# Attention step pipeline: shorter PE/DVE lag, per-edge terms and broadcast constants held in PSUM

A Trainium2 kernel in raw Bass, reviewed for correctness before it was run.

## The reference

~~~python
import numpy as np
import jax
import jax.numpy as jnp
def _softmax(x, axis=-1):
    return jax.nn.softmax(x, axis=axis)
def _gelu(x):
    return jax.nn.gelu(x, approximate=True)
def _silu(x):
    return jax.nn.silu(x)
def _sigmoid(x):
    return jax.nn.sigmoid(x)
def _layernorm(x, axis=-1, eps=1e-05):
    m = jnp.mean(x, axis=axis, keepdims=True)
    v = jnp.var(x, axis=axis, keepdims=True)
    return (x - m) / jnp.sqrt(v + eps)
def _scatter_add(tgt, idx, src, axis=0):
    return tgt.at[idx].add(src)
def _segment_sum(src, seg, n):
    return jax.ops.segment_sum(src, seg, n)
kernel_name = 'mk_gnn_preln_d2_gnn_r8_45853c'
def setup_inputs(seed: int=0):
    np.random.seed(seed)
    _w = jnp.asarray
    def _rec_inputs():
        import jax
        import jax.numpy as jnp
        _gk = jax.random.key(seed)
        x = -0.0005121 + 1.001 * jax.random.normal(jax.random.fold_in(_gk, 1), (6250, 64), jnp.float32)
        src = jax.random.randint(jax.random.fold_in(_gk, 2), (200000,), 0, 6250, jnp.int32)
        dst = jnp.minimum((6250 * jax.random.uniform(jax.random.fold_in(_gk, 3), (200000,)) ** 2.0).astype(jnp.int32), 49999)
        _o = jnp.argsort(dst, stable=True)
        src = src[_o]
        dst = dst[_o]
        edge_attr_64 = -8.16379e-05 + 0.999858 * jax.random.normal(jax.random.fold_in(_gk, 12), (200000, 64), jnp.float32)
        return (x, src, dst, edge_attr_64)
    x, src, dst, edge_attr_64 = _rec_inputs()
    def _L0_gnn_setup():
        import jax, jax.numpy as jnp
        import numpy as np
        N = 6250
        E = 100000
        DIN = 64
        DEMB = 64
        H = 4
        DH = DEMB // H
        DFFN = DIN
        SLOPE = 0.2
        key = jax.random.key(seed)
        ks = jax.random.split(key, 9)
        s = 0.05
        return {'node_attr': jax.random.normal(ks[0], (N, DIN), jnp.float32), 'edge_index': jax.random.randint(ks[1], (E, 2), 0, N, dtype=jnp.int32), 'Wl': jax.random.normal(ks[2], (DEMB, DIN), jnp.float32) * s, 'Wr': jax.random.normal(ks[3], (DEMB, DIN), jnp.float32) * s, 'att': jax.random.normal(ks[4], (1, H, DH), jnp.float32) * s, 'W1': jax.random.normal(ks[5], (DFFN, DEMB + DIN), jnp.float32) * s, 'b1': jnp.zeros((DFFN,), jnp.float32), 'W2': jax.random.normal(ks[6], (DEMB, DFFN), jnp.float32) * s, 'b2': jnp.zeros((DEMB,), jnp.float32)}
    _L0_gnn_all = _L0_gnn_setup()
    _L0_gnn_in = {k: v for k, v in _L0_gnn_all.items() if k in ('Wl', 'Wr', 'att', 'W1', 'b1', 'W2', 'b2')}
    del _L0_gnn_all
    def _L1_gnn_setup():
        import jax, jax.numpy as jnp
        import numpy as np
        N_NODES = 12500
        N_EDGES = 200000
        EMB = 64
        BN_EPS = 1e-05
        key = jax.random.key(seed)
        ks = jax.random.split(key, 8)
        node_feats = jax.random.normal(ks[0], (N_NODES, EMB), dtype=jnp.float32)
        edge_feats = jax.random.normal(ks[1], (N_EDGES, EMB), dtype=jnp.float32)
        src = jax.random.randint(ks[2], (N_EDGES,), 0, N_NODES, dtype=jnp.int32)
        dst = jax.random.randint(ks[3], (N_EDGES,), 0, N_NODES, dtype=jnp.int32)
        lim1 = 1.0 / np.sqrt(EMB)
        lim2 = 1.0 / np.sqrt(2 * EMB)
        W1 = jax.random.uniform(ks[4], (EMB, 2 * EMB), minval=-lim1, maxval=lim1, dtype=jnp.float32)
        b1 = jax.random.uniform(ks[5], (2 * EMB,), minval=-lim1, maxval=lim1, dtype=jnp.float32)
        W2 = jax.random.uniform(ks[6], (2 * EMB, EMB), minval=-lim2, maxval=lim2, dtype=jnp.float32)
        b2 = jax.random.uniform(ks[7], (EMB,), minval=-lim2, maxval=lim2, dtype=jnp.float32)
        bn_gamma = jnp.ones((EMB,), dtype=jnp.float32)
        bn_beta = jnp.zeros((EMB,), dtype=jnp.float32)
        return {'node_feats': node_feats, 'edge_feats': edge_feats, 'src': src, 'dst': dst, 'W1': W1, 'b1': b1, 'W2': W2, 'b2': b2, 'bn_gamma': bn_gamma, 'bn_beta': bn_beta}
    _L1_gnn_all = _L1_gnn_setup()
    _L1_gnn_in = {k: v for k, v in _L1_gnn_all.items() if k in ('W1', 'b1', 'W2', 'b2', 'bn_gamma', 'bn_beta')}
    del _L1_gnn_all
    return {'x': x, 'src': src, 'dst': dst, 'edge_attr_64': edge_attr_64, 'L0_gnn_Wl': _L0_gnn_in['Wl'], 'L0_gnn_Wr': _L0_gnn_in['Wr'], 'L0_gnn_att': _L0_gnn_in['att'], 'L0_gnn_W1': _L0_gnn_in['W1'], 'L0_gnn_b1': _L0_gnn_in['b1'], 'L0_gnn_W2': _L0_gnn_in['W2'], 'L0_gnn_b2': _L0_gnn_in['b2'], 'L1_gnn_W1': _L1_gnn_in['W1'], 'L1_gnn_b1': _L1_gnn_in['b1'], 'L1_gnn_W2': _L1_gnn_in['W2'], 'L1_gnn_b2': _L1_gnn_in['b2'], 'L1_gnn_bn_gamma': _L1_gnn_in['bn_gamma'], 'L1_gnn_bn_beta': _L1_gnn_in['bn_beta']}
def reference(x, src, dst, edge_attr_64, L0_gnn_Wl, L0_gnn_Wr, L0_gnn_att, L0_gnn_W1, L0_gnn_b1, L0_gnn_W2, L0_gnn_b2, L1_gnn_W1, L1_gnn_b1, L1_gnn_W2, L1_gnn_b2, L1_gnn_bn_gamma, L1_gnn_bn_beta):
    import jax
    import jax.numpy as jnp
    def _L0_gnn_ref(node_attr, edge_index, Wl, Wr, att, W1, b1, W2, b2):
        import jax, jax.numpy as jnp
        import numpy as np
        N = 6250
        E = 100000
        DIN = 64
        DEMB = 64
        H = 4
        DH = DEMB // H
        DFFN = DIN
        SLOPE = 0.2
        ngl = (node_attr @ Wl.T).reshape(N, H, DH)
        ngr = (node_attr @ Wr.T).reshape(N, H, DH)
        idx = jnp.concatenate([edge_index, edge_index[:, ::-1]], axis=0)
        src, dst = (idx[:, 0], idx[:, 1])
        gl = ngl[src]
        gr = ngr[dst]
        score = (att * jax.nn.leaky_relu(gl + gr, SLOPE)).sum(-1)
        m = jax.ops.segment_max(score, src, num_segments=N)
        ex = jnp.exp(score - m[src])
        denom = jax.ops.segment_sum(ex, src, num_segments=N)
        alpha = ex / (denom[src] + 1e-16)
        out = jax.ops.segment_sum(gr * alpha[:, :, None], src, num_segments=N)
        out = out.reshape(N, H * DH)
        h = jnp.concatenate([out, node_attr], axis=1)
        h = jax.nn.gelu(h @ W1.T + b1, approximate=False)
        return h @ W2.T + b2
    def _L1_gnn_ref(node_feats, edge_feats, src, dst, W1, b1, W2, b2, bn_gamma, bn_beta):
        import jax, jax.numpy as jnp
        import numpy as np
        N_NODES = 12500
        N_EDGES = 200000
        EMB = 64
        BN_EPS = 1e-05
        n_nodes = node_feats.shape[0]
        msg = node_feats[src] + edge_feats
        agg = jax.ops.segment_sum(msg, dst, num_segments=n_nodes)
        h = jax.nn.relu(agg @ W1 + b1) @ W2 + b2
        mean = jnp.mean(h, axis=0)
        var = jnp.mean(jnp.square(h - mean), axis=0)
        h = (h - mean) * jax.lax.rsqrt(var + BN_EPS) * bn_gamma + bn_beta
        return h
    edge_index_t = jnp.stack([src, dst], axis=1)
    h = jnp.maximum(_layernorm(x, axis=-1), 0.0)
    x = x + _L0_gnn_ref(h, edge_index_t, L0_gnn_Wl, L0_gnn_Wr, L0_gnn_att, L0_gnn_W1, L0_gnn_b1, L0_gnn_W2, L0_gnn_b2)
    h = jnp.maximum(_layernorm(x, axis=-1), 0.0)
    x = x + _L1_gnn_ref(h, edge_attr_64, src, dst, L1_gnn_W1, L1_gnn_b1, L1_gnn_W2, L1_gnn_b2, L1_gnn_bn_gamma, L1_gnn_bn_beta)
    return x
_drawn_inputs = setup_inputs
def setup_inputs(seed=0):
    import zlib
    import numpy as np
    out = dict(_drawn_inputs(seed))
    spreads = {'L0_gnn_b1': (0.0, 0.1),
     'L0_gnn_b2': (0.0, 0.1),
     'L1_gnn_bn_gamma': (1.0, 0.2),
     'L1_gnn_bn_beta': (0.0, 0.1)}
    factors = {'L0_gnn_Wl': 64.0,
     'L0_gnn_Wr': 2.783,
     'L0_gnn_att': 34.984,
     'L1_gnn_b1': 8.0,
     'L1_gnn_b2': 64.0}
    for name, (base, spread) in spreads.items():
        noise = np.random.default_rng([zlib.crc32(name.encode()), seed]).standard_normal(out[name].shape)
        drawn = base * np.exp(spread * noise) if base else spread * noise
        out[name] = jnp.asarray(drawn.astype(out[name].dtype))
    for name, factor in factors.items():
        out[name] = (out[name] * factor).astype(out[name].dtype)
    return out
~~~

## The kernel before

This version passed the check below.

Parts that the change does not touch are left out, as marked.

~~~python
from contextlib import ExitStack
import numpy as np
import concourse.bass as bass
from concourse import mybir
F32 = mybir.dt.float32
BF16 = mybir.dt.bfloat16
I32 = mybir.dt.int32
ALU = mybir.AluOpType
ACT = mybir.ActivationFunctionType
AX = mybir.AxisListType
P = 128
N, E, D = 6250, 200000, 64
HEADS = 4
DH = D // HEADS
SLOPE = 0.2
LN_EPS = 1e-5
BN_EPS = 1e-5
BLOCKS = -(-N // P)
LAST = N - (BLOCKS - 1) * P
EDGE_TILES = 8
EDGE_GROUP = EDGE_TILES * P
EDGE_GROUPS = -(-E // EDGE_GROUP)
FULL_EDGES = (EDGE_GROUPS - 1) * EDGE_GROUP
TAIL_PARTS = (E - FULL_EDGES) // EDGE_TILES
EDGE_COLS = EDGE_GROUPS * EDGE_TILES
FULL_COLS = EDGE_COLS - EDGE_TILES
GROUP_TILES = 4
GROUP = GROUP_TILES * P
LOG_P, LOG_ROW = 7, 12
ROW = 1 << LOG_ROW
SORT_LOG = LOG_P + LOG_ROW
NODE_BITS = 13
NODE_MASK = (1 << NODE_BITS) - 1
KEY_BIT = 1 << (2 * NODE_BITS + 1)
NO_KEY = float(np.array([KEY_BIT | ((1 << 2 * NODE_BITS) - 1)], np.int32).view(np.float32)[0])
CHUNKS = 13
CHUNK_ROWS = 32
GROUPS = 832
assert GROUPS * GROUP >= 2 * E + BLOCKS * (GROUP - 1) and GROUPS * GROUP <= 1 << SORT_LOG
TILES = GROUPS * GROUP_TILES
CHUNK_GROUPS = GROUPS // CHUNKS
CHUNK_TILES = TILES // CHUNKS
ROW_TILES = CHUNK_TILES // CHUNK_ROWS
SCAN = ROW_TILES * P
STEP_GROUPS = 2
STEP_TILES = STEP_GROUPS * GROUP_TILES
STEP = STEP_TILES * P
STEPS = GROUPS // STEP_GROUPS
CHUNK_STEPS = STEPS // CHUNKS
GATHER_SLOTS = 8
LAG = 4
PAD = GATHER_SLOTS * STEP_TILES
SORTED_STEPS = (1 << SORT_LOG) // STEP
FAR = 8192.0
BIG = 1e30
ACCW = DH + 1
SHIFT = 16384
def at_least(eng, sem, value):
    if isinstance(value, int) and value <= 0:
        return
    eng.wait_ge(sem, value)
def load_blocks(eng, tile, dram, sem):
    full = (BLOCKS - 1) * P
    eng.dma_start(tile[:, 0:BLOCKS - 1, :], dram[0:full, :].rearrange("(b p) f -> p b f", p=P)).then_inc(sem, 16)
    eng.dma_start(tile[0:LAST, BLOCKS - 1, :], dram[full:N, :]).then_inc(sem, 16)
def store_blocks(eng, dram, tile, sem):
# ... lines 67 to 78 left out
def layernorm_steps(m, chain, dve, x, h, square, s_var, s_std, turn):
    chain.link(nc_reduce(dve, m.mean[:, :], x[:, :, :]))
    chain.link(dve.tensor_scalar(m.mean[:, :], m.mean[:, :], 1.0 / D, None, ALU.mult))
    spread = m.mean[:, :].unsqueeze(2).to_broadcast([P, BLOCKS, D])
    chain.link(dve.tensor_tensor(h[:, :, :], x[:, :, :], spread, ALU.subtract))
    chain.link(dve.tensor_tensor(square[:, :, :], h[:, :, :], h[:, :, :], ALU.mult))
    chain.link(nc_reduce(dve, m.var[:, :], square[:, :, :]))
# ... lines 86 to 90 left out
    chain.link(dve.tensor_scalar(m.mean[:, :], m.mean[:, :], -0.5, 1.5, ALU.mult, ALU.add))
    chain.link(dve.tensor_tensor(m.rstd[:, :], m.rstd[:, :], m.mean[:, :], ALU.mult))
    spread = m.rstd[:, :].unsqueeze(2).to_broadcast([P, BLOCKS, D])
    return dve.scalar_tensor_tensor(h[:, :, :], h[:, :, :], 0.0, spread, ALU.max, ALU.mult)
def nc_reduce(dve, out, in_, op=ALU.add):
    return dve.tensor_reduce(out, in_, AX.X, op)
def build(nc, t, out, stop=None):
    with ExitStack() as whole:
        m = Memory()
        m.nc, m.t, m.out = nc, t, out
        def sb(name, shape, dt, ctx=whole):
            return ctx.enter_context(nc.sbuf_tensor(name, shape, dt))
        def sem(name):
            return whole.enter_context(nc.semaphore(name))
        m.sb, m.sem = sb, sem
        m.bank = [whole.enter_context(nc.psum_tensor(f"bank{i}", [P, 512], F32)) for i in range(8)]
        m.gr_table = nc.dram_tensor("gr_table", (N, D), F32).ap()
        m.h2_table = nc.dram_tensor("h2_table", (N, D), F32).ap()
        m.gl_table = nc.dram_tensor("gl_table", (BLOCKS, P, D), F32).ap()
        m.gr_rows = nc.dram_tensor("gr_rows", (STEPS, P, STEP_TILES * D), F32).ap()
        m.place_rows = nc.dram_tensor("place_rows", (SORTED_STEPS, STEP), BF16).ap()
        m.pen_rows = nc.dram_tensor("pen_rows", (SORTED_STEPS, SCAN), BF16).ap()
        m.h = sb("h_sb", [P, BLOCKS, D], F32)
        m.src = sb("src_sb", [P, EDGE_COLS], I32)
        m.dst = sb("dst_sb", [P, EDGE_COLS], I32)
        m.ident = sb("ident", [P, P], F32)
        m.ident_bf = sb("ident_bf", [P, P], BF16)
        m.ones = sb("ones", [P, P], F32)
        m.iota_row = sb("iota_row", [P, P], F32)
        m.iota_node = sb("iota_node", [P, BLOCKS], F32)
        m.att = sb("att_sb", [P, D], F32)
        m.w1t_out = sb("w1t_out", [D, D], F32)
        m.w1t_h = sb("w1t_h", [D, D], F32)
# ... lines 124 to 132 left out
        m.rstd = sb("rstd", [P, BLOCKS], F32)
        m.blk_i = sb("blk_i", [1, GROUPS + (LAG + 2) * STEP_GROUPS], I32)
        m.blk_f = sb("blk_f", [1, GROUPS], F32)
        m.step_of = sb("step_of", [1, EDGE_GROUPS + 1], I32)
        m.first_of = sb("first_of", [1, EDGE_GROUPS], I32)
        m.shift = sb("shift", [1, EDGE_GROUPS], I32)
        m.acc = sb("acc", [P, BLOCKS, 3, HEADS * ACCW], F32)
        layer0, keys_ctx = (whole.enter_context(ExitStack()) for _ in range(2))
        m.place = sb("place", [P, TILES + PAD], F32, layer0)
        m.row_of = sb("row_of", [P, TILES + PAD], I32, layer0)
# ... lines 143 to 145 left out
        if stop == "prepare":
            return m
        with ExitStack() as ctx:
            final = sort(m, ctx)
        if stop == "sort":
            return m
        with ExitStack() as ctx:
            decode(m, ctx, final)
        keys_ctx.close()
        if stop == "decode":
            return m
        with ExitStack() as ctx:
            attention(m, ctx)
        layer0.close()
        if stop == "attention":
            return m
        m.x = sb("x_sb", [P, BLOCKS, D], F32)
        m.agg = sb("agg", [P, BLOCKS, D], F32)
# ... lines 164 to 167 left out
        if stop == "nodes0":
            return m
        with ExitStack() as ctx:
            messages(m, ctx)
        with ExitStack() as ctx:
            message_nodes(m, ctx)
        return m
def prepare(m, ctx):
    nc, t, sb, sem, bank = m.nc, m.t, m.sb, m.sem, m.bank
# ... lines 177 to 198 left out
    past = sb("past", [BLOCKS, GROUPS], F32, ctx)
    ordinal = sb("ordinal", [P, GROUP_TILES], F32, ctx)
    pad_key = sb("pad_key", [P, BLOCKS], I32, ctx)
    unused = sb("unused", [P, BLOCKS, GROUP_TILES], I32, ctx)
    junk, junk_act = (m.keys[1][:, i * ROW // 2:(i + 1) * ROW // 2].bitcast(BF16)[:, 0:2 * EDGE_COLS] for i in range(2))
    s_init = sem("s_init")
# ... lines 205 to 223 left out
    VECTOR_COUNTS = 28
    with nc.Block() as block:
# ... lines 226 to 240 left out
        def _(act):
            for dram, tile in (
                (t["L0_gnn_Wl"], w_l0[:, 0, :]), (t["L0_gnn_Wr"], w_l0[:, 1, :]),
                (t["L0_gnn_W1"], w1_l0[:, :]), (t["L0_gnn_W2"], w2_l0[:, :]),
                (t["L0_gnn_att"].rearrange("a h d -> a (h d)").to_broadcast([P, D]), m.att[:, :]),
                (t["L0_gnn_b1"].unsqueeze(1), m.b1_l0[:, :]),
                (t["L0_gnn_b2"].unsqueeze(0).to_broadcast([P, D]), m.b2_l0[:, :]),
# ... lines 248 to 256 left out
            for r, (b, n) in enumerate(rounds):
                act.wait_ge(s_ht_ps, r + 1)
                if r >= 2:
                    act.wait_ge(s_lr_ps, r - 1)
                nc.scalar.copy(ht[r % 2][:, 0:n * P], bank[r % 2][0:D, 0:n * P]).then_inc(s_ht, 1)
                act.wait_ge(s_lr_ps, r + 1)
                terms = bank[2 + r % 2][:, 0:n * P].rearrange("p (b w f) -> p b w f", w=2, f=D)
                nc.scalar.copy(gl[:, b:b + n, :], terms[:, :, 0, :])
                nc.scalar.copy(gr[:, b:b + n, :], terms[:, :, 1, :]).then_inc(s_lr, 1)
            act.wait_ge(s_src_f, 1)
            for b in range(VECTOR_COUNTS, BLOCKS):
# ... lines 268 to 411 left out
def sort(m, ctx):
# ... lines 413 to 422 left out
    HALF = ROW // 2
# ... lines 424 to 426 left out
    with nc.Block() as block:
# ... lines 428 to 512 left out
        def _(act):
            for n in range(turns):
                for k in range(2 * banks):
                    act.wait_ge(s_tr, n * 2 * banks + k + 1)
                    nc.scalar.copy(m.keys[1 - held[n]][:, 512 * k:512 * (k + 1)], bank[k][:, :]).then_inc(s_moved, 1)
    return m.sorted_in
def decode(m, ctx, final):
    nc, sb, sem, bank = m.nc, m.sb, m.sem, m.bank
# ... lines 521 to 537 left out
    def tile_view(tile, k):
        return tile[:, 0:TILES].rearrange("p (r j) -> p j r", j=squares)[:, 4 * k:4 * k + 4, :]
    with nc.Block() as block:
        @block.sync
# ... lines 542 to 557 left out
        def _(act):
            for k in range(8):
                act.wait_ge(s_tr, k + 1)
                squares4 = bank[k][:, :].rearrange("p (j r) -> p j r", j=4)[:, :, 0:rows]
                nc.scalar.copy(tile_view(key_t, k), squares4).then_inc(s_moved, 1)
        @block.vector
        def _(dve):
# ... lines 565 to 590 left out
def attention(m, ctx):
    nc, sb, sem, bank = m.nc, m.sb, m.sem, m.bank
    U = GATHER_SLOTS
    V = 4
    outer = CHUNK_STEPS // U
    SW = STEP_TILES * D
    PAIRS = STEP_TILES * HEADS
    rows = [sb(f"rows{k}", [P, STEP_TILES, D], F32, ctx) for k in range(U)]
    rows2 = [sb(f"rows_again{k}", [P, STEP_TILES, D], F32, ctx) for k in range(V)]
    stage = [sb(f"stage{k}", [P, STEP_TILES], I32, ctx) for k in range(U)]
    place_b = [sb(f"place_b{k}", [P, STEP], BF16, ctx) for k in range(V)]
    hot_t = [sb(f"hot_t{k}", [P, STEP], F32, ctx) for k in range(LAG)]
    gl_s = [sb(f"gl_step{k}", [P, STEP_GROUPS, D], F32, ctx) for k in range(U)]
    hot2 = [sb(f"hot_sum{k}", [P, STEP_TILES, P], BF16, ctx) for k in range(LAG)]
    fore = sb("fore", [P, SCAN], F32, ctx)
    z, leaky = (fore[:, i * SW:(i + 1) * SW].rearrange("p (g f) -> p g f", f=D) for i in range(2))
    wide = sb("wide", [P, SW + STEP_TILES * HEADS * ACCW], F32, ctx)
    top = wide[:, 0:SCAN]
    weighed = wide[:, 0:SW].rearrange("p (g f) -> p g f", f=D)
    rest = wide[:, SW:].rearrange("p (g w) -> p g w", g=STEP_TILES)
    terms = sb("terms", [P, PAIRS, ACCW], F32, ctx)
    parts = [sb(f"parts{k}", [P, STEP_TILES, 3, HEADS * ACCW], BF16, ctx) for k in range(LAG)]
    scores = sb("scores", [P, CHUNK_TILES, HEADS], F32, ctx)
    weights = sb("weights", [P, CHUNK_TILES, HEADS], F32, ctx)
    score_s = sb("score_s", [P, SCAN], F32, ctx)
    pen_s = sb("pen_s", [P, SCAN + 1], BF16, ctx)
    edge_cols = sb("edge_cols", [P, 4], F32, ctx)
    init = sb("init", [P, 2], F32, ctx)
    least = sb("least", [1, HEADS, CHUNK_ROWS + 1], F32, ctx)
    latest = sb("latest", [1, HEADS, CHUNK_ROWS + 1], F32, ctx)
    ahead = sb("ahead", [1, HEADS, CHUNK_ROWS + 1], F32, ctx)
    link = sb("link", [1, HEADS, CHUNK_ROWS], F32, ctx)
    back = sb("back", [1, HEADS, CHUNK_ROWS], F32, ctx)
    inits = sb("inits", [1, 2, P], F32, ctx)
    same = sb("same", [1, HEADS], F32, ctx)
    newer = sb("newer", [1, HEADS], F32, ctx)
# ... lines 627 to 638 left out
    s_hot = sem("s_hot")
    s_hi, s_rest, s_mid, s_parts = sem("s_hi"), sem("s_rest"), sem("s_mid"), sem("s_parts")
    s_step = sem("s_step")
    s_z, s_leaky, s_weighed = sem("s_z"), sem("s_leaky"), sem("s_weighed")
    s_score = sem("s_score")
    s_dve_wait = sem("s_dve_wait")
    s_terms = sem("s_terms")
    s_acc = sem("s_acc")
    s_chain = sem("s_att_dve")
# ... lines 648 to 657 left out
    SCAN_LINKS = 24
    HALF = ROW_TILES // 2
    class Part:
        def __init__(self, c):
            known = isinstance(c, int)
            self.c = c
            self.score = not known or c < CHUNKS
            self.sum = not known or c >= 1
    def loop(eng, part, body):
        body(part, part.c * outer, True)
        with eng.Fori(part.c * outer + 1, part.c * outer + outer) as j:
            body(part, j, False)
    def walk(eng, turn):
        for c in range(2):
            turn(Part(c))
        with eng.Fori(2, CHUNKS) as c:
            turn(Part(c))
        turn(Part(CHUNKS))
    def sums_of(slot, i):
        return bank[4 + slot][:, i * 3 * HEADS * ACCW:(i + 1) * 3 * HEADS * ACCW]
    terms_by_tile = terms[:, :, :].rearrange("p (g h) w -> p g (h w)", h=HEADS)
    def place_loads(j, k):
        return (j * (U // V) + k // V + 1) * 16
    with nc.Block() as block:
        @block.gpsimd
        def _(pool):
            def body(j):
                for k in range(U):
                    q = U * j + k
                    at_least(pool, s_store[k], j * 16)
                    at_least(pool, s_z, q - U + 1)
                    pool.wait_ge(s_staged, q + 1)
                    pool.sem_inc(s_pool, 1)
                    for g in range(STEP_TILES):
                        pool.indirect_dma_start(rows[k][:, g, :], None, m.gr_table[:, :],
                                                bass.IndirectOffsetOnAxis(stage[k][:, g:g + 1], 0)).then_inc(s_gath[k], 16)
# ... lines 694 to 697 left out
        def _(sp):
            def load_place(q, slot):
                at_least(sp, s_hot, q - V + 1)
                sp.dma_start(place_b[slot][:, :], m.place_rows[bass.ds(q, 1), :].to_broadcast([P, STEP])
                             ).then_inc(s_place[slot], 16)
            def load_left(q, slot):
                for i in range(STEP_GROUPS):
                    blk = sp.value_load(m.blk_i[0:1, bass.ds(q * STEP_GROUPS + i, 1)], min_val=0, max_val=BLOCKS - 1)
                    sp.dma_start(gl_s[slot][:, i, :], m.gl_table[bass.ds(blk, 1), :, :].rearrange("b p f -> p (b f)")
                                 ).then_inc(s_gl[slot], 16)
            def body(part, j, first):
                for k in range(U):
                    q, r = U * j + k, U * j + k - CHUNK_STEPS
                    if part.sum:
                        at_least(sp, s_terms, r - V + 1)
                        sp.dma_start(rows2[k % V][:, :, :].rearrange("p g f -> p (g f)"),
                                     m.gr_rows[bass.ds(r, 1), :, :].rearrange("q p f -> p (q f)")
                                     ).then_inc(s_load[k % V], 16)
                    if part.score:
                        load_place(q + LAG + 2, (k + LAG + 2) % V)
                        load_left(q + LAG + 2, (k + LAG + 2) % U)
                        sp.wait_ge(s_gath[k], (j + 1) * 16 * STEP_TILES)
                        sp.dma_start(m.gr_rows[bass.ds(q, 1), :, :].rearrange("q p f -> p (q f)"),
                                     rows[k][:, :, :].rearrange("p g f -> p (g f)")).then_inc(s_store[k], 16)
            for q in range(LAG + 2):
                load_place(q, q % V)
                load_left(q, q)
            def turn(part):
                loop(sp, part, body)
                if part.score:
                    for k in range(U):
                        sp.wait_ge(s_store[k], (part.c * outer + outer) * 16)
                    sp.sem_inc(s_sp, 1)
            walk(sp, turn)
            for q in range(STEPS + LAG + 2 - V, STEPS + LAG + 2):
                sp.wait_ge(s_place[q % V], (q // V + 1) * 16)
                sp.wait_ge(s_gl[q % U], (q // U + 1) * 16 * STEP_GROUPS)
        @block.tensor
        def _(pe):
            def left(slot, loads):
                pe.wait_ge(s_gl[slot], loads * 16 * STEP_GROUPS)
                for g in range(STEP_TILES):
                    last = pe.matmul(bank[slot % LAG][:, g * D:(g + 1) * D], hot_t[slot % LAG][:, g * P:(g + 1) * P],
                                     gl_s[slot][:, g // GROUP_TILES, :], start=True, stop=True)
                return last
            def scatter(slot):
                for g in range(STEP_TILES):
                    last = pe.matmul(sums_of(slot, g // GROUP_TILES), hot2[slot][:, g, :],
                                     parts[slot][:, g, :, :].rearrange("p w f -> p (w f)"),
                                     start=g % GROUP_TILES == 0, stop=g % GROUP_TILES == GROUP_TILES - 1)
                return last
            def body(part, j, first):
                for k in range(U):
# ... lines 751 to 753 left out
                    else:
                        pe.wait_ge(s_hot, q + LAG + 1)
                    if part.score:
                        last = left((k + LAG) % U, j + (k + LAG) // U + 1)
                    if part.sum:
                        last = scatter(k % LAG)
                    last.then_inc(s_step, 1)
            def scan(part):
# ... lines 762 to 765 left out
                for g in range(ROW_TILES):
                    last = pe.transpose(bank[6 + g // HALF][:, g % HALF * P:(g % HALF + 1) * P], top[:, g * P:(g + 1) * P],
                                        m.ident[:, :])
                last.then_inc(s_scores_ps, 1)
# ... lines 770 to 787 left out
                last.then_inc(s_back_ps, 1)
            for q in range(LAG):
                pe.wait_ge(s_hot, q + 1)
                left(q, 1).then_inc(s_step, 1)
            def turn(part):
                loop(pe, part, body)
                if part.score:
                    scan(part)
            walk(pe, turn)
        def half_of_weights(i):
            return (weights[:, :, :].rearrange("p (r g) h -> p g h r", g=ROW_TILES)[:, i * HALF:(i + 1) * HALF],
                    bank[6 + i][:, :].rearrange("p (g h r) -> p g h r", g=HALF, h=HEADS))
        @block.scalar
        def _(act):
            def load_pens(c):
                for h in range(HEADS):
                    act.dma_start(pen_s[h * CHUNK_ROWS:(h + 1) * CHUNK_ROWS, 0:SCAN],
                                  m.pen_rows[bass.ds(c * CHUNK_ROWS, CHUNK_ROWS), :]).then_inc(s_pens, 16)
            load_pens(0)
            def body(part, j, first):
                if not part.sum:
                    return
                for k in range(U):
                    r = U * j + k - CHUNK_STEPS
                    act.wait_ge(s_terms, r + 1)
                    nc.scalar.copy(parts[k % LAG][:, :, 0, :], terms_by_tile).then_inc(s_hi, 1)
                    act.wait_ge(s_rest, r + 1)
                    nc.scalar.copy(parts[k % LAG][:, :, 1, :], rest[:, :, :]).then_inc(s_mid, 1)
            def turn(part):
                c = part.c
                if part.sum:
                    loop(act, part, body)
                if not part.score:
                    return
                act.wait_ge(s_score, (c + 1) * CHUNK_STEPS)
                nc.scalar.copy(top[:, :].rearrange("p (g h r) -> p g h r", g=ROW_TILES, h=HEADS),
                               scores[:, :, :].rearrange("p (r g) h -> p g h r", g=ROW_TILES)
                               ).then_inc(s_sorted, 1)
                act.wait_ge(s_scores_ps, c + 1)
                nc.scalar.copy(score_s[:, 0:HALF * P], bank[6][:, :]).then_inc(s_score_s, 1)
                if part.sum:
                    act.wait_ge(s_again_arg, c)
                    nc.scalar.activation(again[:, 0:HEADS], again[:, 0:HEADS], ACT.Exp).then_inc(s_again, 1)
                act.wait_ge(s_arg, c + 1)
                nc.scalar.activation(score_s[:, :], score_s[:, :], ACT.Exp).then_inc(s_exp, 1)
                if not isinstance(c, int) or c + 1 < CHUNKS:
                    load_pens(c + 1)
                act.wait_ge(s_back_ps, c + 1)
                out, in_ = half_of_weights(0)
                nc.scalar.copy(out, in_).then_inc(s_weights_act, 1)
            walk(act, turn)
            act.wait_ge(s_pens, (CHUNKS + 1) * 16 * HEADS)
        @block.vector
        def _(dve):
            chain = Chain(dve, s_chain)
            att = m.att[:, :].unsqueeze(1).to_broadcast([P, STEP_TILES, D])
            places = m.iota_row[:, :].unsqueeze(1).to_broadcast([P, STEP_TILES, P])
            def hot_of(q, slot, place_slot, loads):
                dve.wait_ge(s_place[place_slot], loads)
                dve.tensor_scalar(hot_t[slot][:, :], place_b[place_slot][:, :], m.iota_node[:, 0:1], None, ALU.is_equal
                                  ).then_inc(s_hot, 1)
            def stage_of(k, q):
                return dve.tensor_scalar(stage[k][:, :], m.row_of[:, bass.ds(q * STEP_TILES, STEP_TILES)], 0.0, None,
                                         ALU.add)
            def accumulate(r, slot, i):
                blk = dve.value_load(m.blk_i[0:1, bass.ds(r * STEP_GROUPS + i, 1)], min_val=0, max_val=BLOCKS - 1)
                sums = m.acc[:, bass.ds(blk, 1), :, :].rearrange("p b w f -> p (b w f)")
                at_least(dve, s_acc, STEP_GROUPS * r + i)
                dve.tensor_tensor(sums, sums, sums_of(slot, i), ALU.add).then_inc(s_acc, 1)
            def body(part, j, first):
                for k in range(U):
                    q, r = U * j + k, U * j + k - CHUNK_STEPS
                    add = part.sum and not (first and k < LAG)
                    tile = q * STEP_TILES - part.c * CHUNK_TILES
                    if not isinstance(tile, int):
                        tile = nc.s_assert_within(tile, 0, CHUNK_TILES - STEP_TILES, skip_runtime_bounds_check_because=
                                                  "a chunk's steps are its tiles")
                    dve.wait_ge(s_step, q + 1)
                    if part.score:
                        dve.wait_ge(s_gath[k], (j + 1) * 16 * STEP_TILES)
                        dve.tensor_tensor(z[:, :, :], bank[k % LAG][:, 0:SW].rearrange("p (g f) -> p g f", f=D),
                                          rows[k][:, :, :], ALU.add).then_inc(s_z, 1)
                    if part.sum:
                        weight = weights[:, bass.ds(tile, STEP_TILES), :].rearrange("p g h -> p (g h)")
                        dve.wait_ge(s_load[k % V], place_loads(j - outer, k))
                        dve.tensor_tensor(terms[:, :, 0:DH],
                                          rows2[k % V][:, :, :].rearrange("p g (h f) -> p (g h) f", f=DH),
                                          weight.unsqueeze(2).to_broadcast([P, PAIRS, DH]), ALU.mult)
                        dve.tensor_copy(terms[:, :, DH:ACCW], weight.unsqueeze(2)).then_inc(s_terms, 1)
                    if add:
                        accumulate(r - LAG, k % LAG, 0)
                    if part.score:
                        hot_of(q + LAG, k % LAG, (k + LAG) % V, place_loads(j, k + LAG))
                        dve.wait_ge(s_z, q + 1)
                        dve.scalar_tensor_tensor(leaky[:, :, :], z[:, :, :], SLOPE, z[:, :, :], ALU.mult,
                                                 ALU.max).then_inc(s_leaky, 1)
                    if add:
                        accumulate(r - LAG, k % LAG, 1)
                    if part.sum:
                        dve.wait_ge(s_hi, r + 1)
                        dve.tensor_tensor(rest[:, :, :], terms_by_tile, parts[k % LAG][:, :, 0, :], ALU.subtract
                                          ).then_inc(s_rest, 1)
                        at = m.place[:, bass.ds(r * STEP_TILES, STEP_TILES)].unsqueeze(2).to_broadcast([P, STEP_TILES, P])
                        dve.tensor_tensor(hot2[k % LAG][:, :, :], places, at, ALU.is_equal)
                    if part.score:
                        dve.wait_ge(s_leaky, q + 1)
                        dve.tensor_tensor(weighed[:, :, :], leaky[:, :, :], att, ALU.mult).then_inc(s_weighed, 1)
                        at_least(dve, s_gath[(k - 1) % U], (j + (k > 0)) * 16 * STEP_TILES)
                        stage_of((k - 1) % U, q + U - 1).then_inc(s_staged, 1)
                    if part.sum:
                        dve.wait_ge(s_mid, r + 1)
                        dve.tensor_tensor(parts[k % LAG][:, :, 2, :], rest[:, :, :], parts[k % LAG][:, :, 1, :], ALU.subtract
                                          ).then_inc(s_parts, 1)
                    if part.score:
                        dve.wait_ge(s_weighed, q + 1)
                        dve.sem_inc(s_dve_wait, 1)
                        nc_reduce(dve, scores[:, bass.ds(tile, STEP_TILES), :].rearrange("p g h -> p (g h)"),
                                  weighed[:, :, :].rearrange("p g (h f) -> p (g h) f", f=DH)).then_inc(s_score, 1)
            def scan(part):
                c = part.c
                down = slice(None, None, -1)
                dve.wait_ge(s_pens, (c + 1) * 16 * HEADS)
                dve.tensor_copy(edge_cols[:, 0:1], pen_s[:, 0:1])
                nc_reduce(dve, edge_cols[:, 1:2], pen_s[:, 1:SCAN], ALU.min)
                dve.wait_ge(s_scores_ps, c + 1)
                dve.tensor_copy(score_s[:, HALF * P:], bank[7][:, :]).then_inc(s_score_s, 1)
                dve.wait_ge(s_score_s, 2 * (c + 1))
                chain.link(dve.tensor_tensor_scan(fore[:, :], pen_s[:, 0:SCAN], score_s[:, :], -BIG, ALU.add, ALU.max))
                chain.link(dve.tensor_tensor_scan(top[:, down], pen_s[:, 1:SCAN + 1][:, down], score_s[:, down], -BIG,
                                                  ALU.add, ALU.max))
                dve.tensor_copy(edge_cols[:, 2:3], fore[:, SCAN - 1:SCAN])
                dve.tensor_copy(edge_cols[:, 3:4], top[:, 0:1]).then_inc(s_edge, 1)
                edges = bank[6][0:1, :].rearrange("p (v h r) -> p v h r", v=4, h=HEADS)
                first, others, last_fore, first_back = (edges[:, v] for v in range(4))
# ... lines 922 to 936 left out
                if part.sum:
                    chain.link(dve.tensor_tensor(newer[:, :], latest[:, :, 0], back[:, :, 0], ALU.max))
                    chain.link(dve.tensor_tensor(newer[:, :], latest[:, :, 0], newer[:, :], ALU.subtract))
                    chain.link(dve.tensor_copy(again[:, HEADS:HEADS + 1], m.place[0:1, bass.ds(c * CHUNK_TILES, 1)]))
                    dve.tensor_tensor(again[:, 0:HEADS], newer[:, :], same[:, :], ALU.mult).then_inc(s_again_arg, 1)
# ... lines 942 to 947 left out
                if part.sum:
                    chain.link(dve.tensor_copy(again_all[:, :], bank[7][:, 2:3 + HEADS]))
                chain.link(dve.tensor_tensor_scan(fore[:, :], pen_s[:, 0:SCAN], score_s[:, :], init[:, 0:1], ALU.add, ALU.max))
                chain.link(dve.tensor_tensor_scan(top[:, down], pen_s[:, 1:SCAN + 1][:, down], score_s[:, down], init[:, 1:2],
                                                  ALU.add, ALU.max))
                chain.link(dve.tensor_tensor(top[:, :], top[:, :], fore[:, :], ALU.max))
                dve.tensor_tensor(score_s[:, :], score_s[:, :], top[:, :], ALU.subtract).then_inc(s_arg, 1)
                if part.sum:
                    blk = dve.value_load(m.blk_i[0:1, bass.ds(c * CHUNK_GROUPS, 1)], min_val=0, max_val=BLOCKS - 1)
                    chain.link(dve.tensor_scalar(is_node[:, :], m.iota_node[:, 0:1], again_all[:, HEADS:HEADS + 1], None,
                                                 ALU.is_equal))
                    chain.link(dve.tensor_scalar(factor[:, :], again_all[:, 0:HEADS], -1.0, is_node[:, 0:1], ALU.add,
                                                 ALU.mult))
                    chain.link(dve.tensor_scalar(factor[:, :], factor[:, :], 1.0, None, ALU.add))
                    sums = m.acc[:, bass.ds(blk, 1), :, :].rearrange("p b w (h f) -> p (b w) h f", f=ACCW)
                    chain.link(dve.tensor_tensor(sums, sums, factor[:, :].unsqueeze(1).unsqueeze(3).to_broadcast(
                        [P, 3, HEADS, ACCW]), ALU.mult))
                dve.wait_ge(s_back_ps, c + 1)
                out, in_ = half_of_weights(1)
                dve.tensor_copy(out, in_).then_inc(s_weights_dve, 1)
                dve.wait_ge(s_weights_dve, c + 1)
                dve.wait_ge(s_weights_act, c + 1)
            for k in range(U - 1):
                stage_of(k, k).then_inc(s_staged, 1)
            chain.link(dve.memset(m.acc[:, :, :, :], 0.0))
            dve.memset(pen_s[:, SCAN:SCAN + 1], 0.0)
            dve.memset(least[:, :, :], -BIG)
            dve.memset(latest[:, :, :], -BIG)
            dve.memset(link[:, :, :], -BIG)
            chain.link(dve.memset(inits[:, :, :], -BIG))
            for q in range(LAG):
                hot_of(q, q, q % V, (q // V + 1) * 16)
            def turn(part):
                c = part.c
                loop(dve, part, body)
                if part.sum:
                    for i in range(LAG):
                        dve.wait_ge(s_step, c * CHUNK_STEPS + CHUNK_STEPS + i + 1)
                        for g in range(STEP_GROUPS):
                            accumulate((c - 1) * CHUNK_STEPS + CHUNK_STEPS - LAG + i, i, g)
                    dve.wait_ge(s_acc, c * CHUNK_GROUPS)
                if part.score:
                    before = chain.n
                    if not isinstance(c, int):
# ... lines 992 to 996 left out
def attention_nodes(m, ctx):
# ... lines 998 to 1014 left out
    with nc.Block() as block:
# ... lines 1016 to 1065 left out
        def _(act):
            def move(r):
# ... lines 1068 to 1070 left out
                act.wait_ge(s_in_ps, r + 1)
                nc.scalar.copy(mixed_t[r % 2][:, 0:n * P], bank[r % 2][0:D, 0:n * P]).then_inc(s_in, 1)
                nc.scalar.copy(normed_t[r % 2][:, 0:n * P], bank[6 + r % 2][0:D, 0:n * P]).then_inc(s_in, 1)
            def gelu(r):
                n = rounds[r][1]
# ... lines 1076 to 1088 left out
        def _(dve):
            chain = Chain(dve, s_chain)
            by_head = m.acc[:, :, 0, :].rearrange("p b (h w) -> p b h w", w=ACCW)
            dve.memset(m.x[:, BLOCKS - 1, :], 0.0).then_inc(s_preset, 1)
            for w in (2, 1):
                chain.link(dve.tensor_tensor(m.acc[:, :, w - 1, :], m.acc[:, :, w - 1, :], m.acc[:, :, w, :], ALU.add))
            chain.link(dve.tensor_scalar(share[:, :].rearrange("p (b h) -> p b h", h=HEADS), by_head[:, :, :, DH], 1e-16, None,
                                         ALU.add))
            chain.link(dve.reciprocal(share[:, :], share[:, :]))
            dve.tensor_tensor(mixed[:, :, :].rearrange("p b (h f) -> p b h f", f=DH), by_head[:, :, :, 0:DH],
                              share[:, :].rearrange("p (b h) -> p b h", h=HEADS).unsqueeze(3).to_broadcast(
                                  [P, BLOCKS, HEADS, DH]), ALU.mult).then_inc(s_mixed, 1)
            dve.wait_ge(s_x, 32)
            chain.link(dve.tensor_tensor(m.x[:, :, :], m.x[:, :, :],
                                         m.b2_l0[:, :].unsqueeze(1).to_broadcast([P, BLOCKS, D]), ALU.add))
            for r, (b, n) in enumerate(rounds):
                dve.wait_ge(s_out_ps, r + 1)
# ... lines 1106 to 1110 left out
def messages(m, ctx):
    nc, sb, sem, bank = m.nc, m.sb, m.sem, m.bank
    attrs = m.t["edge_attr_64"]
    U = 4
# ... lines 1115 to 1227 left out
def message_nodes(m, ctx):
# ... lines 1229 to 1246 left out
    with nc.Block() as block:
# ... lines 1248 to 1286 left out
        def _(act):
            def move(r):
# ... lines 1289 to 1291 left out
                act.wait_ge(s_in_ps, r + 1)
                nc.scalar.copy(agg_t[r % 2][:, 0:n * P], bank[r % 2][0:D, 0:n * P]).then_inc(s_in, 1)
            def result(r):
                b, n = rounds[r]
# ... lines 1296 to 1345 left out
_INS = ['x', 'src', 'dst', 'edge_attr_64', 'L0_gnn_Wl', 'L0_gnn_Wr', 'L0_gnn_att', 'L0_gnn_W1', 'L0_gnn_b1',
        'L0_gnn_W2', 'L0_gnn_b2', 'L1_gnn_W1', 'L1_gnn_b1', 'L1_gnn_W2', 'L1_gnn_b2', 'L1_gnn_bn_gamma',
        'L1_gnn_bn_beta']
def kernel(**inputs):
# ... lines 1350 to 1353 left out
    for name in _INS:
        a = np.ascontiguousarray(inputs[name])
        arrays[f"in_{name}"] = a
        t[name] = nc.dram_tensor(f"in_{name}", a.shape, mybir.dt.from_np(a.dtype), kind="ExternalInput").ap()
    out = nc.dram_tensor("out_0", (N, D), F32, kind="ExternalOutput").ap()
# ... lines 1359 to 1362 left out
~~~

## The change

The attention loop's lag between TensorE and VectorE drops from four steps to two, so the gathered left terms need only banks 0-1 and the scattered sums only banks 2-3. The freed banks become working space. Banks 6 and 7 are allocated as one two-bank tensor, `pair`, which holds the weighted terms and, in place, the remainder of the three-way bf16 split. The iota row and attention vector are copied once into bank 5. VectorE and ScalarE then read these operands from PSUM rather than SBUF, the SBUF buffers `wide` and `terms` shrink or disappear, and the second accumulate moves ahead of the leaky step.

~~~diff
--- before.py
+++ after.py
@@ -47,9 +47,9 @@
 STEP = STEP_TILES * P
 STEPS = GROUPS // STEP_GROUPS
 CHUNK_STEPS = STEPS // CHUNKS
 GATHER_SLOTS = 8
-LAG = 4
+LAG = 2
 PAD = GATHER_SLOTS * STEP_TILES
 SORTED_STEPS = (1 << SORT_LOG) // STEP
 FAR = 8192.0
 BIG = 1e30
@@ -102,9 +102,11 @@
             return ctx.enter_context(nc.sbuf_tensor(name, shape, dt))
         def sem(name):
             return whole.enter_context(nc.semaphore(name))
         m.sb, m.sem = sb, sem
-        m.bank = [whole.enter_context(nc.psum_tensor(f"bank{i}", [P, 512], F32)) for i in range(8)]
+        m.bank = [whole.enter_context(nc.psum_tensor(f"bank{i}", [P, 512], F32)) for i in range(6)]
+        m.pair = whole.enter_context(nc.psum_tensor("pair", [P, 1024], F32))
+        m.bank += [m.pair[:, 0:512], m.pair[:, 512:1024]]
         m.gr_table = nc.dram_tensor("gr_table", (N, D), F32).ap()
         m.h2_table = nc.dram_tensor("h2_table", (N, D), F32).ap()
         m.gl_table = nc.dram_tensor("gl_table", (BLOCKS, P, D), F32).ap()
         m.gr_rows = nc.dram_tensor("gr_rows", (STEPS, P, STEP_TILES * D), F32).ap()
@@ -603,13 +605,15 @@
     gl_s = [sb(f"gl_step{k}", [P, STEP_GROUPS, D], F32, ctx) for k in range(U)]
     hot2 = [sb(f"hot_sum{k}", [P, STEP_TILES, P], BF16, ctx) for k in range(LAG)]
     fore = sb("fore", [P, SCAN], F32, ctx)
     z, leaky = (fore[:, i * SW:(i + 1) * SW].rearrange("p (g f) -> p g f", f=D) for i in range(2))
-    wide = sb("wide", [P, SW + STEP_TILES * HEADS * ACCW], F32, ctx)
-    top = wide[:, 0:SCAN]
-    weighed = wide[:, 0:SW].rearrange("p (g f) -> p g f", f=D)
-    rest = wide[:, SW:].rearrange("p (g w) -> p g w", g=STEP_TILES)
-    terms = sb("terms", [P, PAIRS, ACCW], F32, ctx)
+    top = sb("top", [P, SCAN], F32, ctx)
+    weighed = top[:, 0:SW].rearrange("p (g f) -> p g f", f=D)
+    TW = GROUP_TILES * HEADS * ACCW
+    terms = m.pair[:, :].rearrange("p (b c) -> p b c", b=STEP_GROUPS)[:, :, 0:TW]
+    terms_by_tile = terms.rearrange("p b (g w) -> p b g w", g=GROUP_TILES)
+    terms_by_pair = terms.rearrange("p b (x w) -> p b x w", w=ACCW)
+    iota_ps, att_ps = bank[5][:, 0:P], bank[5][:, P:P + D]
     parts = [sb(f"parts{k}", [P, STEP_TILES, 3, HEADS * ACCW], BF16, ctx) for k in range(LAG)]
     scores = sb("scores", [P, CHUNK_TILES, HEADS], F32, ctx)
     weights = sb("weights", [P, CHUNK_TILES, HEADS], F32, ctx)
     score_s = sb("score_s", [P, SCAN], F32, ctx)
@@ -673,10 +677,11 @@
         with eng.Fori(2, CHUNKS) as c:
             turn(Part(c))
         turn(Part(CHUNKS))
     def sums_of(slot, i):
-        return bank[4 + slot][:, i * 3 * HEADS * ACCW:(i + 1) * 3 * HEADS * ACCW]
-    terms_by_tile = terms[:, :, :].rearrange("p (g h) w -> p g (h w)", h=HEADS)
+        return bank[2 + slot][:, i * 3 * HEADS * ACCW:(i + 1) * 3 * HEADS * ACCW]
+    def part_of(slot, w):
+        return parts[slot][:, :, w, :].rearrange("p (b g) w -> p b g w", b=STEP_GROUPS)
     def place_loads(j, k):
         return (j * (U // V) + k // V + 1) * 16
     with nc.Block() as block:
         @block.gpsimd
@@ -809,11 +814,11 @@
                     return
                 for k in range(U):
                     r = U * j + k - CHUNK_STEPS
                     act.wait_ge(s_terms, r + 1)
-                    nc.scalar.copy(parts[k % LAG][:, :, 0, :], terms_by_tile).then_inc(s_hi, 1)
+                    nc.scalar.copy(part_of(k % LAG, 0), terms_by_tile).then_inc(s_hi, 1)
                     act.wait_ge(s_rest, r + 1)
-                    nc.scalar.copy(parts[k % LAG][:, :, 1, :], rest[:, :, :]).then_inc(s_mid, 1)
+                    nc.scalar.copy(part_of(k % LAG, 1), terms_by_tile).then_inc(s_mid, 1)
             def turn(part):
                 c = part.c
                 if part.sum:
                     loop(act, part, body)
@@ -839,10 +844,10 @@
             act.wait_ge(s_pens, (CHUNKS + 1) * 16 * HEADS)
         @block.vector
         def _(dve):
             chain = Chain(dve, s_chain)
-            att = m.att[:, :].unsqueeze(1).to_broadcast([P, STEP_TILES, D])
-            places = m.iota_row[:, :].unsqueeze(1).to_broadcast([P, STEP_TILES, P])
+            att = att_ps.unsqueeze(1).to_broadcast([P, STEP_TILES, D])
+            places = iota_ps.unsqueeze(1).to_broadcast([P, STEP_TILES, P])
             def hot_of(q, slot, place_slot, loads):
                 dve.wait_ge(s_place[place_slot], loads)
                 dve.tensor_scalar(hot_t[slot][:, :], place_b[place_slot][:, :], m.iota_node[:, 0:1], None, ALU.is_equal
                                   ).then_inc(s_hot, 1)
@@ -869,24 +874,26 @@
                                           rows[k][:, :, :], ALU.add).then_inc(s_z, 1)
                     if part.sum:
                         weight = weights[:, bass.ds(tile, STEP_TILES), :].rearrange("p g h -> p (g h)")
                         dve.wait_ge(s_load[k % V], place_loads(j - outer, k))
-                        dve.tensor_tensor(terms[:, :, 0:DH],
-                                          rows2[k % V][:, :, :].rearrange("p g (h f) -> p (g h) f", f=DH),
-                                          weight.unsqueeze(2).to_broadcast([P, PAIRS, DH]), ALU.mult)
-                        dve.tensor_copy(terms[:, :, DH:ACCW], weight.unsqueeze(2)).then_inc(s_terms, 1)
+                        weight = weight.rearrange("p (b x) -> p b x", b=STEP_GROUPS).unsqueeze(3)
+                        dve.tensor_tensor(terms_by_pair[:, :, :, 0:DH],
+                                          rows2[k % V][:, :, :].rearrange("p (b g) (h f) -> p b (g h) f", f=DH, b=STEP_GROUPS),
+                                          weight.to_broadcast([P, STEP_GROUPS, PAIRS // STEP_GROUPS, DH]), ALU.mult)
+                        dve.tensor_copy(terms_by_pair[:, :, :, DH:ACCW], weight).then_inc(s_terms, 1)
                     if add:
                         accumulate(r - LAG, k % LAG, 0)
                     if part.score:
                         hot_of(q + LAG, k % LAG, (k + LAG) % V, place_loads(j, k + LAG))
+                    if add:
+                        accumulate(r - LAG, k % LAG, 1)
+                    if part.score:
                         dve.wait_ge(s_z, q + 1)
                         dve.scalar_tensor_tensor(leaky[:, :, :], z[:, :, :], SLOPE, z[:, :, :], ALU.mult,
                                                  ALU.max).then_inc(s_leaky, 1)
-                    if add:
-                        accumulate(r - LAG, k % LAG, 1)
                     if part.sum:
                         dve.wait_ge(s_hi, r + 1)
-                        dve.tensor_tensor(rest[:, :, :], terms_by_tile, parts[k % LAG][:, :, 0, :], ALU.subtract
+                        dve.tensor_tensor(terms_by_tile, terms_by_tile, part_of(k % LAG, 0), ALU.subtract
                                           ).then_inc(s_rest, 1)
                         at = m.place[:, bass.ds(r * STEP_TILES, STEP_TILES)].unsqueeze(2).to_broadcast([P, STEP_TILES, P])
                         dve.tensor_tensor(hot2[k % LAG][:, :, :], places, at, ALU.is_equal)
                     if part.score:
@@ -895,9 +902,9 @@
                         at_least(dve, s_gath[(k - 1) % U], (j + (k > 0)) * 16 * STEP_TILES)
                         stage_of((k - 1) % U, q + U - 1).then_inc(s_staged, 1)
                     if part.sum:
                         dve.wait_ge(s_mid, r + 1)
-                        dve.tensor_tensor(parts[k % LAG][:, :, 2, :], rest[:, :, :], parts[k % LAG][:, :, 1, :], ALU.subtract
+                        dve.tensor_tensor(part_of(k % LAG, 2), terms_by_tile, part_of(k % LAG, 1), ALU.subtract
                                           ).then_inc(s_parts, 1)
                     if part.score:
                         dve.wait_ge(s_weighed, q + 1)
                         dve.sem_inc(s_dve_wait, 1)
@@ -969,8 +976,10 @@
                 dve.wait_ge(s_weights_act, c + 1)
             for k in range(U - 1):
                 stage_of(k, k).then_inc(s_staged, 1)
             chain.link(dve.memset(m.acc[:, :, :, :], 0.0))
+            chain.link(dve.tensor_copy(iota_ps, m.iota_row[:, :]))
+            chain.link(dve.tensor_copy(att_ps, m.att[:, :]))
             dve.memset(pen_s[:, SCAN:SCAN + 1], 0.0)
             dve.memset(least[:, :, :], -BIG)
             dve.memset(latest[:, :, :], -BIG)
             dve.memset(link[:, :, :], -BIG)
~~~

## The check

The check is the build for the chip, then a run in the instruction-level simulator with its race detector on. The run must end, and the outputs must be finite and agree with the reference within bounds. The ways it can end:

A. it passes
B. a data race: two accesses to the same memory (SBUF, PSUM or DRAM) that nothing orders, a PSUM bank conflict among them
C. a semaphore race: a wait that different increments can meet, or an increment or clear that is not ordered with a wait and can change what the wait sees
D. deadlock or hang: instructions wait on each other for ever, whether the build finds the cycle, the simulator stops, or the run times out
E. NaN or inf turns up in an output or on the way
F. wrong values: finite, but they differ from the reference by more than the check allows
G. a read of memory that was never written or still holds another tile's data, or an access out of bounds
H. the build refuses the kernel: no space, an operand or instruction that the hardware rules do not allow, or a check of the builder such as low-precision accumulation
I. the chip stops the program with an error

## The review, before the run

**Pair banks 6/7 in a step (highest risk).** VectorE writes `terms_by_pair`. ScalarE reads after `act.wait_ge(s_terms, r + 1)`. VectorE overwrites in place only after `dve.wait_ge(s_hi, r + 1)`. ScalarE re-reads after `s_rest`, and VectorE takes the last part after `s_mid`.
- While ScalarE reads 6/7, VectorE touches banks 2/3 (accumulate), bank 5 (`places`, `att`) or SBUF. No bank is shared.
- The next step's write follows VectorE's own last read. That same-engine WAR has a passing precedent: old `rest`, and `weighed` after `nc_reduce`.

**Pair against the scan.** TensorE transposes `top` into banks 6/7.
- `top` is filled by ScalarE after `s_score >= (c + 1) * CHUNK_STEPS`. The reduce carrying that increment follows VectorE's last pair read, and ScalarE's pair reads precede its `s_sorted`. The wait at the head of TensorE's scan is not shown, but it must already cover `s_sorted`, because TensorE reads `top`.
- On leaving, VectorE waits `s_back_ps`, `s_weights_dve` and `s_weights_act` before the next chunk writes terms.

**Lag counts.** TensorE issues 2 initial increments, then one per step, so step q gives `s_step` = q+3.
- VectorE's wait for q+1 covers `left(q)` and the scatter of r-2, which is what `accumulate(r - LAG, ...)` reads.
- The final drain waits up to 13*32+32+2 = 450. The total is 2+14*32 = 450.
- 32 and 8 are both divisible by 2, so slots line up across chunks and trips.

**Banks 0-3.**
- `left(q+2)` rewrites bank k%2 after `s_hot` q+3, or after `s_parts` r+1 from step q. Both follow `z(q)`.
- The scatter of r rewrites bank 2+k%2 after `s_parts`, which follows both accumulates of r-2.
- A TensorE step q still running while VectorE is in q+1 uses the opposite bank. VectorE cannot enter q+2 until that step is done.

**SBUF rings of two.** `hot_t`, `hot2` and `parts` are rewritten at step q after `s_step` q+1, so their TensorE readers at r-2 or `left(q)` have finished. ScalarE inherits this through `s_terms`.

**Loads.**
- SP preloads 4 steps and loads q+4 at step q, waiting `s_hot >= q+1`. That frees `place_b` (V=4).
- For `gl_s`, hot q'-4 is produced in VectorE step q'-6, which has seen `left(q'-6)`. Slot reuse needs only `left(q'-8)`.
- Each slot's previous load has been waited for before its semaphore is raised again.
- `blk_i` holds 832+8 = 840 entries and the largest index is 419*2+1 = 839. `place_rows` has 512 rows and 420 are needed.

**Deadlock.** The distance from SP to VectorE/TensorE use is unchanged: the `place_b` and `gl_s` data used at step q is loaded at SP step q-2. TensorE step q waits for VectorE step q, and VectorE step q+1 needs only TensorE step q-1. The moved accumulate has no dependency on `s_z` or `s_leaky`.

**Shapes.** TW = 4*4*17 = 272 columns, which fits in 512. `terms_by_pair` is [P,2,16,17] and `terms_by_tile` is [P,2,4,68]. `part_of` strides are 816, 204, 1. Every value read is written first. Three free dimensions already appear in this kernel's `tensor_tensor` calls.

**Hardware rules.** The Trainium skill's PSUM page allows a VectorE instruction at most one tensor input from PSUM. Each changed instruction has at most one: z, rest, hot2, weighed and the last part all pair PSUM with SBUF. PSUM writes are fp32. The Advanced Engine Details page says one instruction may read several PSUM banks. Six banks plus 4 KiB is exactly 16 KiB.

**Bank 5.** Both copies are chained before use, and only VectorE reads them. The visible scan code uses only banks 6 and 7.

**Chain counts.** Two links are added before the loops. `before = chain.n` suggests the loop base is relative, and the scan's links are unchanged.

**Numerics.** The same fp32 values go through the same operations.

**Least trusted.** The two-bank VectorE writes to `pair`, because no written rule shown covers a write across banks, together with the hidden scan lines, should one of them use bank 5.

A 86%, B 5%, C 1%, D 2%, E 0.5%, F 1.5%, G 1%, H 2.5%, I 0.5%

Forecast: A.

## The result

The version failed with a data race.

~~~text
RaceCondition: Single-core race (core 0)
WRITE(pair) without proper synchronization with prior op READ(pair) which is DVE instruction #1067, but this WRITE is only synchronized with DVE instructions through #1065.
Prior Instruction I-7719 : DVE TensorTensor wait:S[s_mid]>=1 out=[dt.bfloat16@parts0_set+136:[[1632, 128], [204, 8], [1, 68]]] in=[dt.float32@pair_set:[[1024, 128], [512, 2], [1, 272]], dt.bfloat16@parts0_set+68:[[1632, 128], [204, 8], [1, 68]]] op=AluOpType.subtract  update:S[s_parts]++1
Current Instruction I-7727 : DVE TensorTensor wait:S[s_load1]>=16 out=[dt.float32@pair_set:[[1024, 128], [512, 2], [17, 16], [1, 16]]] in=[dt.float32@rows_again1_set:[[512, 128], [1, 512]], dt.float32@weights_set+32:[[1024, 128], [1, 32], [0, 16]]] op=AluOpType.mult 
~~~

## The repair

A later version passed the same check. Against the failing version:

~~~diff
--- before.py
+++ after.py
@@ -870,18 +870,19 @@
                     dve.wait_ge(s_step, q + 1)
                     if part.score:
                         dve.wait_ge(s_gath[k], (j + 1) * 16 * STEP_TILES)
                         dve.tensor_tensor(z[:, :, :], bank[k % LAG][:, 0:SW].rearrange("p (g f) -> p g f", f=D),
                                           rows[k][:, :, :], ALU.add).then_inc(s_z, 1)
                     if part.sum:
                         weight = weights[:, bass.ds(tile, STEP_TILES), :].rearrange("p g h -> p (g h)")
                         dve.wait_ge(s_load[k % V], place_loads(j - outer, k))
                         weight = weight.rearrange("p (b x) -> p b x", b=STEP_GROUPS).unsqueeze(3)
+                        at_least(dve, s_parts, r)
                         dve.tensor_tensor(terms_by_pair[:, :, :, 0:DH],
                                           rows2[k % V][:, :, :].rearrange("p (b g) (h f) -> p b (g h) f", f=DH, b=STEP_GROUPS),
                                           weight.to_broadcast([P, STEP_GROUPS, PAIRS // STEP_GROUPS, DH]), ALU.mult)
                         dve.tensor_copy(terms_by_pair[:, :, :, DH:ACCW], weight).then_inc(s_terms, 1)
                     if add:
                         accumulate(r - LAG, k % LAG, 0)
                     if part.score:
                         hot_of(q + LAG, k % LAG, (k + LAG) % V, place_loads(j, k + LAG))
                     if add:
~~~

## Why

The change makes `terms` and the old `rest` one buffer, the two-bank tensor `pair`. That moves the last VectorE read of the terms to the end of a step:

`dve.tensor_tensor(part_of(k % LAG, 2), terms_by_tile, part_of(k % LAG, 1), ALU.subtract`

The next step overwrites the same bytes with `dve.tensor_tensor(terms_by_pair[:, :, :, 0:DH], ...)`. No wait between the two shows that the subtract has finished.

The operands place the report. The prior instruction waits `s_mid>=1`, so r = 0, and it writes `parts0_set+136`, which is part 2 (2 × 68) of slot 0. The current instruction waits `s_load1>=16`, which is k = 1 with j equal to `outer`, so r = 1. These are the first two sum steps, q = 32 and q = 33.

The waits that VectorE meets between the subtract and the write are these:

- `dve.wait_ge(s_weighed, q + 1)` at q = 32. It proves the `weighed` multiply, which is issued before the subtract.
- `dve.wait_ge(s_step, q + 1)` at q = 33, value 34. TensorE reaches 34 with its 2 initial increments plus steps 0 to 31, all before any sum step.
- `s_gath[1]`. Its gather waits for `s_staged` 34, from VectorE step 26 (staging runs `q + U - 1` ahead), and for `s_z` 26, from step 25.
- `s_load[1]`. SP issues that load after `at_least(sp, s_terms, r - V + 1)`, which is no wait at r = 1.

The newest VectorE instruction proved complete is therefore `weighed`. In code order `weighed`, `stage_of` and the subtract follow one another. This fits "through #1065" against a read at #1067, if these three are numbered consecutively.

Before the change the same order of steps was covered. VectorE last read `terms` in the `rest` subtract. That raised `s_rest`, ScalarE waited for it before raising `s_mid`, and VectorE waited for `s_mid`. The late subtract read `rest`, which the next step wrote only after `dve.wait_ge(s_hi, r + 1)`. ScalarE raises `s_hi` only after `s_terms`, which a VectorE instruction later than that subtract raises.

The repair is one line, `at_least(dve, s_parts, r)`, before the first write of `terms_by_pair`. `s_parts` is raised once per sum step by the late subtract, so at step r the value r means that the subtract of step r-1 has completed. At r = 0 the helper returns without a wait. The increment belongs to an earlier VectorE instruction, so the wait adds no cycle of waits. It orders the exact read that the tool named, on every trip, so it is a cure and not a way of silencing the check. The later version passed with it.

The wait also covers the `tensor_copy` into `terms_by_pair[:, :, :, DH:ACCW]`, which is issued after it. By the code the gap exists on every step-to-step passage within a part that sums, including the closing `Part(CHUNKS)` trips, where there is no `weighed` wait at all. Between parts the drain's last `s_step` wait covers the last scatter, which needs the last subtract. The run stopped at the first one.

`LAG = 2`, the copies into bank 5 and the two-bank shape of the writes are not the cause. The moved `accumulate` is not either: `add` is false for k = 0 and k = 1 on this first trip. ScalarE's reads of `pair` were ordered through `s_hi` and `s_mid`.

## On a chip

Harm on a chip is not shown. The Trainium skill's VectorE page measures stale data for a same-engine read after a write with no semaphore, and says that one intervening VectorE instruction removed it. This fault is a write after a read: `nc_reduce` and `z` lie between the two in the reported trip, but no VectorE data instruction lies between them in the closing sum-only trips, and the page measures neither case.

## The review in hindsight

The step that went wrong is: "The next step's write follows VectorE's own last read. That same-engine WAR has a passing precedent: old `rest`, and `weighed` after `nc_reduce`." It looked at the right pair of instructions and let program order close the question.

The precedents were not checked for what ordered them. Old `rest` was rewritten after `dve.wait_ge(s_hi, r + 1)`, which follows a `s_terms` increment issued after the previous read. `weighed` is rewritten after `dve.wait_ge(s_leaky, q + 1)`, and that increment also comes from a VectorE instruction after the previous `nc_reduce`. The new write of `terms_by_pair` has, in its own step, only `s_step`, `s_gath` and `s_load` in front of it.

The review had itself worked out that VectorE's `s_step` wait for q+1 covers `left(q)` and the scatter of r-2. That shows this wait cannot vouch for the subtract of r-1. The place named as least trusted, the writes to `pair`, was the right buffer for the wrong reason.

## What to carry to other kernels

When two buffers are merged or an operation is made in place, find the new last reader and list every wait between it and the next write, on the same engine too. For each wait, name the newest instruction of that engine that its increment proves complete. In this run the race detector did not accept program order on VectorE as ordering between a read and a later write. A passing same-engine precedent on VectorE counts only once the wait or explicit drain that ordered it has been found and the new site has one like it.
